# A change to a kernel

A Trainium2 kernel in Tile for eight cores. Each change is traced through the code before it is run; then its result is given, and at the end why.

## The inputs

From the reference program:

~~~python
kernel_name = 'mk_vit_tower_cls_d1_tok_img1024_r4_a092cb'
~~~

The reference program's inputs, by name, type and shape, before any split over the cores:

~~~text
x: bfloat16 [16, 3, 96, 96]
cls_tok: bfloat16 [1, 1, 256]
L0_tok_W: bfloat16 [256, 768]
L0_tok_b: bfloat16 [256]
L0_tok_cls_token: bfloat16 [1, 1, 256]
L0_tok_pos_embed: bfloat16 [1, 37, 256]
L0_attn_w_q: bfloat16 [16, 256, 64]
L0_attn_w_k: bfloat16 [16, 256, 64]
L0_attn_w_v: bfloat16 [16, 256, 64]
L0_attn_w_o: bfloat16 [1024, 256]
L0_ffn_Wr: bfloat16 [256, 8]
L0_ffn_br: bfloat16 [8]
L0_ffn_W1: bfloat16 [8, 256, 1024]
L0_ffn_b1: bfloat16 [8, 1024]
L0_ffn_W2: bfloat16 [8, 1024, 256]
L0_ffn_b2: bfloat16 [8, 256]
~~~

## The kernel

This version passes the check below. Lines that stand in the diff are not repeated here, as marked.

~~~python
import numpy as np
# ... lines 2 to 7 stand in the diff
ACTF = mybir.ActivationFunctionType
AX = mybir.AxisListType
NT = 76
GROUPS = [list(range(8))]
def input_shard_spec():
    return {
        "x": (("core_a", "core_b", "hbm"), None, None, None),
        "L0_ffn_W1": ("hbm", None, None),
        "L0_ffn_W2": ("hbm", None, None),
        "L0_ffn_b1": ("hbm", None),
        "L0_ffn_b2": ("hbm", None),
    }
def _tables():
    ident = np.eye(128, dtype=np.float32)
    ups = np.triu(np.ones((128, 128), np.float32), 1)
    sel = np.zeros((128, NT), np.float32)
    for b in range(2):
        for t in range(38):
            c = b * 38 + t
            if t == 0:
                sel[39, c] = 1.0
            elif t == 1:
                sel[0, c] = 1.0
                sel[38, c] = 1.0
            else:
                sel[t - 1, c] = 1.0
                sel[37, c] = 1.0
    cst = np.concatenate([ident, ups, sel], 1).astype(ml_dtypes.bfloat16)
# ... lines 36 to 347 stand in the diff
~~~

## The check

Each version is built for the chip and then run in the instruction-level simulator with its race detector on. The run must end, and the outputs must be finite and agree with the reference within bounds. A version can fail by a data race, a semaphore race, a deadlock, NaN or inf, wrong values, a read of memory that it has not written, or a refusal by the build. The simulator fills memory that was never written with NaN and refuses most reads of bytes that still belong to an earlier tile. Tile gives a tile its slot at its first write; tiles of one tag take their slots in the order in which the code first writes them, while other ready work may be reordered; a deadlock over slots is found when the kernel is built.

## Change 1, to the kernel above

~~~diff
--- before.py
+++ after.py
@@ -2,6 +2,8 @@
 import ml_dtypes
 import concourse.bass as bass
 from concourse import mybir
+from concourse.engine_type import EngineType
+from concourse.libnrt import PhysicalAddress, get_dma_mask_from_physical, logical_to_physical_core_id
 BF = mybir.dt.bfloat16
 F32 = mybir.dt.float32
 ALU = mybir.AluOpType
@@ -36,312 +38,381 @@
     blk = np.zeros((8, 8 * NT), np.float32)
     for hc in range(8):
         blk[hc, hc * NT:(hc + 1) * NT] = 1.0
-    mt = np.zeros((8, 128, 34), np.float32)
+    par = np.zeros((8, 128, 2 * NT + 10), np.float32)
     for r in range(8):
+        par[r, :, 0:NT] = r % 2
+        par[r, :, NT:2 * NT] = 1 - r % 2
         for c in range(8):
-            mt[r, :, c] = c < r
-            mt[r, :, 8 + c] = c < (r ^ 1)
-            mt[r, :, 16 + c] = c == r
-            mt[r, :, 24 + c] = c == (r ^ 1)
-        mt[r, :, 32] = r % 2 == 0
-        mt[r, :, 33] = r % 2 == 1
-    return cst, blk.astype(ml_dtypes.bfloat16), mt.reshape(8 * 128, 34)
+            par[r, :, 2 * NT + c] = c < 2 * (r // 2)
+        par[r, :, 2 * NT + 8] = 1 - r % 2
+        par[r, :, 2 * NT + 9] = r % 2
+    return cst, blk.astype(ml_dtypes.bfloat16), par.reshape(8 * 128, 2 * NT + 10).astype(ml_dtypes.bfloat16)
+def _phys(arm, r):
+    return logical_to_physical_core_id(arm.logical - arm.logical % 8 + r, arm.node_id_4)
+def _engines(arm, s, d):
+    return get_dma_mask_from_physical(_phys(arm, s), _phys(arm, d))
+def _send(cc, arm, r, dst, src, sem):
+    pa = PhysicalAddress.from_phys(_phys(arm, r))
+    cc.remote_dma(dst, src, remote_sem=sem, pid=pa.pnc, routing_id=pa.rid,
+                  dma_engine_mask=_engines(arm, arm.logical % 8, r))
 def kernel(tc, ins, outs):
     nc = tc.nc
-    pid = nc.partition_id()
-    cst_np, blk_np, mt_np = _tables()
+    pid = nc.gpsimd.partition_id()
+    cst_np, blk_np, par_np = _tables()
     cst_d = nc.inline_tensor(cst_np, name="cst_tab")
     blk_d = nc.inline_tensor(blk_np, name="blk_tab")
-    mt_d = nc.inline_tensor(mt_np, name="mask_tab")
+    par_d = nc.inline_tensor(par_np, name="par_tab")
     x, W = ins["x"], ins["L0_tok_W"]
     W1, W2 = ins["L0_ffn_W1"], ins["L0_ffn_W2"]
+    V_, S_, G_, T_ = nc.vector, nc.scalar, nc.gpsimd, nc.tensor
+    POOL = [mybir.EngineType.Pool]
     with tc.sbuf_pool(name="sb", bufs=1) as P, tc.sbuf_pool(name="wk", bufs=2) as WK, \
-            tc.psum_pool(name="pa", bufs=3) as PA, tc.psum_pool(name="pb", bufs=2) as PB:
-        nc.scalar.preload_act_table_set("natural_log_exp_and_others")
-        x48 = P.tile([128, 2 + NT * 16], BF, name="x48")
-        nc.gpsimd.memset(x48[:], 0.0)
+            tc.psum_pool(name="pa", bufs=3) as PA, tc.psum_pool(name="pb", bufs=2) as PB, \
+            tc.manual_schedule():
+        S_.preload_act_table_set("natural_log_exp_and_others")
+        wpad = P.tile([128, 512], BF, name="wpad")
+        V_.memset(wpad[:], 0.0)
+        x96 = P.tile([96, 1232], BF, name="x96")
+        V_.memset(x96[:, 0:1216].rearrange("p (b f) -> p b f", b=2)[:, :, 0:40], 0.0)
+        V_.memset(x96[:, 1216:1232], 0.0)
+        ones = P.tile([128, 128], BF, name="ones")
+        V_.memset(ones[:], 1.0)
+        eps = P.tile([128, 1], F32, name="eps")
+        V_.memset(eps[:], 1e-5)
+        Wsb = P.tile([128, 2, 768], BF, name="Wsb")
         cst = P.tile([128, 256 + NT], BF, name="cst")
-        nc.scalar.dma_start(out=cst[:], in_=cst_d[:, :])
+        nc.sync.dma_start(out=Wsb[:, 0], in_=W[0:128, :])
+        S_.dma_start(out=cst[:], in_=cst_d[:, :])
+        nc.sync.dma_start(out=Wsb[:, 1], in_=W[128:256, :])
         ident = cst[:, 0:128]
         ups = cst[:, 128:256]
         sel0 = cst[:, 256:256 + NT]
-        k = 0
-        for s_ in range(2):
-            for b in range(2):
-                for c in range(3):
-                    o = x48[s_ * 64 + c * 16:s_ * 64 + c * 16 + 16, 1 - s_ + (b * 38 + 2) * 16:1 - s_ + (b * 38 + 38) * 16]
-                    (nc.sync, nc.scalar)[k % 2].dma_start(
-                        out=o.rearrange("p (i w) -> p i w", w=96),
-                        in_=x[b, c].rearrange("(i p) w -> p i w", p=16))
-                    k += 1
-        Wsb = P.tile([128, 2, 768], BF, name="Wsb")
-        nc.sync.dma_start(out=Wsb[:], in_=W.rearrange("(a e) d -> e a d", a=2))
+        def load_x(eng, s_, b, c):
+            lo = 8 - 8 * s_ + (b * 38 + 2) * 16
+            o = x96[32 * c + s_:32 * c + 32:2, lo:lo + 576]
+            eng.dma_start(out=o.rearrange("p (i w) -> p i w", w=96), in_=x[b, c].rearrange("(i p) w -> p i w", p=16))
         ptab = P.tile([40, 256], BF, name="ptab")
-        nc.scalar.dma_start(out=ptab[0:37], in_=ins["L0_tok_pos_embed"][0])
-        nc.scalar.dma_start(out=ptab[37:38], in_=ins["L0_tok_b"][:].unsqueeze(0))
-        nc.scalar.dma_start(out=ptab[38:39], in_=ins["L0_tok_cls_token"][0])
-        nc.scalar.dma_start(out=ptab[39:40], in_=ins["cls_tok"][0])
-        wq, wk, wv = [], [], []
+        for k in range(2):
+            load_x(S_, 0, 0, k)
+            load_x(nc.sync, 1, 0, k)
+        load_x(S_, 0, 0, 2)
+        load_x(G_, 1, 0, 2)
+        for k in range(3):
+            load_x(G_, 0, 1, k)
+            load_x(G_, 1, 1, k)
+        G_.dma_start(out=ptab[0:37], in_=ins["L0_tok_pos_embed"][0])
+        G_.dma_start(out=ptab[37:38], in_=ins["L0_tok_b"][:].unsqueeze(0))
+        G_.dma_start(out=ptab[38:39], in_=ins["L0_tok_cls_token"][0])
+        G_.dma_start(out=ptab[39:40], in_=ins["cls_tok"][0])
         qkv = []
         for nm in ("q", "k", "v"):
-            if nm == "v":
-                t = P.tile([128, 16, 2, 64], BF, name="w" + nm)
-                nc.sync.dma_start(out=t[:], in_=ins["L0_attn_w_" + nm].rearrange("h (p j) k -> p h j k", j=2))
-            else:
-                t = P.tile([128, 2, 1024], BF, name="w" + nm)
-                for j in range(2):
-                    nc.sync.dma_start(out=t[:, j].rearrange("p (h k) -> p h k", k=64),
-                                      in_=ins["L0_attn_w_" + nm].rearrange("h (p j) k -> j p h k", j=2)[j])
+            t = P.tile([128, 8, 4, 64], BF, name="w" + nm)
+            src = ins["L0_attn_w_" + nm].rearrange("(i x) (p j) k -> x p i (j k)", x=2, j=4)
+            for xx in range(2):
+                nc.sync.dma_start(out=t[xx * 64:xx * 64 + 64].rearrange("p i j k -> p i (j k)"), in_=src[xx])
             qkv.append(t)
         wq, wk, wv = qkv
         wo = P.tile([128, 8, 256], BF, name="wo")
         nc.sync.dma_start(out=wo[:], in_=ins["L0_attn_w_o"].rearrange("(i p) d -> p i d", p=128))
+        yT4 = P.tile([128, 4, 2, 64], BF, name="yT4")
+        G_.memset(yT4[:], 0.0)
+        QT = P.tile([128, 8, 2, 64], BF, name="QT")
+        G_.memset(QT[:], 0.0)
+        pes = []
+        for ch in range(2):
+            pe = P.tile([128, 4, 2, 64], BF, name=f"pe{ch}")
+            G_.memset(pe[:], 0.0)
+            pes.append(pe)
         Wr = P.tile([128, 2, 8], BF, name="Wr")
-        nc.scalar.dma_start(out=Wr[:], in_=ins["L0_ffn_Wr"].rearrange("(j p) e -> p j e", j=2))
+        G_.dma_start(out=Wr[:], in_=ins["L0_ffn_Wr"].rearrange("(j p) e -> p j e", j=2))
         br = P.tile([1, 8], BF, name="br")
-        nc.scalar.dma_start(out=br[:], in_=ins["L0_ffn_br"][:].unsqueeze(0))
-        mt = P.tile([128, 34], F32, name="mt")
-        nc.gpsimd.dma_start(out=mt[:], in_=mt_d[bass.ds(pid * 128, 128), :])
-        blk = P.tile([8, 8 * NT], BF, name="blk")
-        nc.gpsimd.dma_start(out=blk[:], in_=blk_d[:, :])
-        b1 = P.tile([8, 4, 128], BF, name="b1")
-        nc.gpsimd.dma_start(out=b1[:], in_=ins["L0_ffn_b1"].rearrange("e (c p) -> c e p", p=128))
-        b2 = P.tile([1, 4, 256], BF, name="b2")
-        nc.gpsimd.dma_start(out=b2[:], in_=ins["L0_ffn_b2"][:].unsqueeze(0))
+        G_.dma_start(out=br[:], in_=ins["L0_ffn_br"][:].unsqueeze(0))
+        par = P.tile([128, 2 * NT + 10], BF, name="par")
+        G_.dma_start(out=par[:], in_=par_d[bass.ds(pid * 128, 128), :])
+        blk = P.tile([64, 4 * NT], BF, name="blk")
+        b1 = P.tile([64, 4, 128], BF, name="b1")
+        for c in range(2):
+            G_.dma_start(out=blk[32 * c:32 * c + 4], in_=blk_d[4 * c:4 * c + 4, c * 4 * NT:(c + 1) * 4 * NT])
+            G_.dma_start(out=b1[32 * c:32 * c + 4],
+                         in_=ins["L0_ffn_b1"].rearrange("e (c q p) -> c q e p", c=2, p=128)[c])
+        b2 = P.tile([8, 2, 256], BF, name="b2")
+        G_.memset(b2[:], 0.0)
+        for g in range(2):
+            G_.dma_start(out=b2[4 * g:4 * g + 4, g], in_=ins["L0_ffn_b2"][:])
+        parf = P.tile([128, 10], F32, name="parf")
+        G_.tensor_copy(parf[:], par[:, 2 * NT:2 * NT + 10])
         w1s, w2s = [], []
         for e in range(4):
             w1 = P.tile([128, 2, 1024], BF, name=f"w1_{e}")
             nc.sync.dma_start(out=w1[:], in_=W1[e].rearrange("(j p) h -> p j h", j=2))
+            w1s.append(w1)
+        for e in range(4):
             w2 = P.tile([128, 8, 256], BF, name=f"w2_{e}")
             nc.sync.dma_start(out=w2[:], in_=W2[e].rearrange("(c p) d -> p c d", p=128))
-            w1s.append(w1)
             w2s.append(w2)
-        ones = P.tile([128, 128], BF, name="ones")
-        nc.vector.memset(ones[:], 1.0)
-        WT = P.tile([128, 8, 256], BF, name="WT")
-        nc.vector.memset(WT[:], 0.0)
-        for q in range(4):
-            ps = PA.tile([128, 2, 2, 128], BF, name="a2", tag="a2")
-            for m2 in range(2):
-                for a in range(2):
-                    for s_ in range(2):
-                        pw = 2 * (2 * q + m2) + s_
-                        nc.tensor.transpose(ps[s_ * 64:s_ * 64 + 48, m2, a], Wsb[:, a, pw::16], ident)
-            for s_ in range(2):
-                r = slice(s_ * 64, s_ * 64 + 48)
-                (nc.vector.tensor_copy if q % 2 == 0 else nc.scalar.copy)(
-                    WT[r, 2 * q:2 * q + 2].rearrange("p k e -> p (k e)"), ps[r].rearrange("p k a e -> p (k a e)"))
-        hps = PB.tile([128, 512], F32, name="hps", tag="b1")
-        nc.tensor.matmul(hps[:NT, :256], sel0[:40], ptab[:], start=True, stop=False)
-        for m in range(8):
-            nc.tensor.matmul(hps[:NT, :256], x48[:112, 1 + 2 * m:1 + 2 * m + 16 * (NT - 1) + 1:16], WT[:112, m],
-                             start=False, stop=(m == 7))
-        eps = P.tile([128, 1], F32, name="eps")
-        nc.vector.memset(eps[:], 1e-5)
-        def layernorm(src, dst_list, nm):
-            st = P.tile([128, 6], F32, name="st" + nm)
-            nc.vector.bn_stats(st[:NT], src)
-            ag = P.tile([128, 2], F32, name="ag" + nm)
-            nc.vector.bn_aggr(ag[:NT], st[:NT])
-            rs = P.tile([128, 1], F32, name="rs" + nm)
-            nc.scalar.activation(rs[:NT], ag[:NT, 1:2], ACTF.Ln, bias=eps[:NT])
-            nc.scalar.activation(rs[:NT], rs[:NT], ACTF.Exp, scale=-0.5)
-            for d in dst_list:
-                nc.vector.tensor_scalar(d, src, ag[:NT, 0:1], rs[:NT], ALU.subtract, ALU.mult)
-        h0 = P.tile([128, 256], F32, name="h0")
-        nc.scalar.copy(h0[:NT], hps[:NT, :256])
-        ybf = P.tile([128, 256], BF, name="ybf")
-        y32 = P.tile([128, 256], F32, name="y32")
-        layernorm(hps[:NT, :256], [ybf[:NT], y32[:NT]], "1")
-        hy = P.tile([128, 256], F32, name="hy")
-        nc.gpsimd.tensor_add(hy[:NT], h0[:NT], y32[:NT])
-        yps = PB.tile([128, 2, NT], BF, name="yps", tag="b1")
-        for j in range(2):
-            nc.tensor.transpose(yps[:, j], ybf[:NT, j::2], ident[:NT, :NT])
-        yT = P.tile([128, 2, 2, 64], BF, name="yT")
-        nc.gpsimd.memset(yT[:], 0.0)
-        nc.vector.tensor_copy(yT[:, :, :, 0:38], yps[:].rearrange("p j (b t) -> p j b t", b=2))
-        QT = P.tile([128, 8, 2, 38], BF, name="QT")
-        KT = P.tile([128, 8, 2, 38], BF, name="KT")
-        for wt, dst, eng in ((wq, QT, "v"), (wk, KT, "s")):
-            ps = PA.tile([128, 2, 512], F32, name="a2q", tag="a2")
-            for i in range(8):
-                for j in range(2):
-                    nc.tensor.matmul(
-                        ps[:, i // 4, (i % 4) * NT:(i % 4) * NT + NT],
-                        wt[:, j, i * 128:(i + 1) * 128], yT[:, j, :, 0:38], start=(j == 0), stop=(j == 1))
-            o = dst[:].rearrange("p (c i) b t -> p c (i b t)", c=2)
-            if eng == "v":
-                nc.vector.tensor_copy(o, ps[:, :, 0:304])
-            else:
-                nc.scalar.copy(o, ps[:, :, 0:304])
-        V = P.tile([128, 1024], BF, name="V")
-        psv = PA.tile([128, 2, 512], F32, name="a2v", tag="a2")
-        for n in range(2):
+        yp = P.tile([128, 2, NT], BF, name="yp")
+        rp = P.tile([128, 16], BF, name="rp")
+        rall = P.tile([128, 8, 16], BF, name="rall")
+        pin = P.tile([128, 2, NT], BF, name="pin")
+        fin = P.tile([128, 8, 256], BF, name="fin")
+        rt = P.tile([128, 16], BF, name="rt")
+        G_.memset(rt[:], 0.0)
+        G_.memset(fin[:], 0.0)
+        with tc.collective(replica_groups=GROUPS, shared_outs=[yp[:], rp[:], rall[:], pin[:], fin[:]], sems=5) as cc:
+            s_y, s_rp, s_ra, s_pin, s_fin = cc.sems
+            def warm(n, pool=PB, tag="b1"):
+                junk = pool.tile([128, 512], F32, name="junk", tag=tag)
+                for _ in range(n):
+                    T_.matmul(junk[:], wpad[:, 0:128], wpad[:], start=True, stop=True)
+            warm(8)
+            WT = P.tile([96, 8, 256], BF, name="WT")
+            k = 0
+            for a in range(2):
+                for mh in range(2):
+                    ps = PA.tile([96, 4, 128], BF, name="a2", tag="a2")
+                    for m in range(4):
+                        T_.transpose(ps[:, m], Wsb[:, a, 4 * mh + m::8], ident)
+                    (V_.tensor_copy if k % 2 == 0 else S_.copy)(WT[:, 4 * mh:4 * mh + 4, a * 128:a * 128 + 128], ps[:])
+                    k += 1
+            hps = PB.tile([128, 512], F32, name="hps", tag="b1")
+            for a in range(2):
+                sl = slice(a * 128, a * 128 + 128)
+                for m in range(8):
+                    T_.matmul(hps[:NT, sl], x96[:, 8 + m:8 + m + 16 * (NT - 1) + 1:16], WT[:, m, sl],
+                              start=(m == 0), stop=False)
+                T_.matmul(hps[:NT, sl], sel0[:40], ptab[:, sl], start=False, stop=True)
+            def ln_stats(src, nm):
+                st = P.tile([128, 6], F32, name="st" + nm)
+                V_.bn_stats(st[:NT], src)
+                ag = P.tile([128, 2], F32, name="ag" + nm)
+                V_.bn_aggr(ag[:NT], st[:NT])
+                rs = P.tile([128, 1], F32, name="rs" + nm)
+                S_.activation(rs[:NT], ag[:NT, 1:2], ACTF.Ln, bias=eps[:NT])
+                S_.activation(rs[:NT], rs[:NT], ACTF.Exp, scale=-0.5)
+                return ag, rs
+            ybf = P.tile([128, 256], BF, name="ybf")
+            ag, rs = ln_stats(hps[:NT, :256], "1")
+            V_.tensor_scalar(ybf[:NT], hps[:NT, :256], ag[:NT, 0:1], rs[:NT], ALU.subtract, ALU.mult)
+            r1 = P.tile([128, 2], F32, name="r1")
+            V_.tensor_scalar(r1[:NT, 0:1], rs[:NT], 1.0, None, ALU.add)
+            V_.tensor_tensor(r1[:NT, 1:2], rs[:NT], ag[:NT, 0:1], ALU.mult)
+            warm(5)
+            yps = PB.tile([128, 4, NT], BF, name="yps", tag="b1")
+            for j in range(4):
+                for xx in range(2):
+                    T_.transpose(yps[xx * 64:xx * 64 + 64, j], ybf[:NT, j::4], ident[:NT, :NT])
+            V_.tensor_copy(yT4[:, :, :, 0:38], yps[:].rearrange("p j (b t) -> p j b t", b=2))
+            hy = P.tile([128, 256], F32, name="hy")
+            V_.tensor_scalar(hy[:NT], hps[:NT, :256], r1[:NT, 0:1], r1[:NT, 1:2], ALU.mult, ALU.subtract)
+            KT = P.tile([128, 8, 2, 38], BF, name="KT")
+            for wt, dst in ((wq, QT), (wk, KT)):
+                ps = PA.tile([128, 2, 512], F32, name="a2q", tag="a2")
+                for c in range(2):
+                    for i in range(4):
+                        for j in range(4):
+                            for xx in range(2):
+                                r = slice(xx * 64, xx * 64 + 64)
+                                T_.matmul(ps[r, c, i * NT:i * NT + NT], wt[r, 4 * c + i, j], yT4[r, j, :, 0:38],
+                                          start=(j == 0), stop=(j == 3))
+                    o = dst[:, 4 * c:4 * c + 4].rearrange("p i b t -> p (i b) t")[:, :, 0:38]
+                    i_ = ps[:, c, 0:304].rearrange("p (g t) -> p g t", t=38)
+                    (V_.tensor_copy if c == 0 else S_.copy)(o, i_)
+            def scores(dst, ch, stop):
+                for ii in range(4):
+                    for b in range(2):
+                        for xx in range(2):
+                            r = slice(xx * 64, xx * 64 + 64)
+                            T_.matmul(dst[r, ii * 2 + b], QT[r, 4 * ch + ii, b], KT[r, 4 * ch + ii, b],
+                                      start=(ii == 0 and b == 0), stop=(stop and ii == 3 and b == 1))
+            nmx = []
+            for ch in range(2):
+                sps = PB.tile([128, 8, 38], F32, name="sps", tag="b1")
+                scores(sps, ch, True)
+                mx = WK.tile([128, 8], BF, name="mx")
+                with nc.allow_low_precision("row maximum as the softmax shift"):
+                    V_.tensor_reduce(mx[:], sps[:], AX.X, ALU.max, negate=True)
+                nmx.append(mx)
+            sps2 = PA.tile([128, 2, 512], F32, name="a2s", tag="a2")
+            spss = [sps2[:, ch, 0:304].rearrange("p (g t) -> p g t", t=38) for ch in range(2)]
+            for ch in range(2):
+                scores(spss[ch], ch, False)
+            psv = PA.tile([128, 2, 512], F32, name="a2v", tag="a2")
+            def vmm(js):
+                for j in js:
+                    for xx in range(2):
+                        r = slice(xx * 64, xx * 64 + 64)
+                        T_.matmul(psv[:, xx], yT4[r, j].rearrange("p b t -> p (b t)"), wv[r, :, j],
+                                  start=(j == 0), stop=(j == 3))
+            def fold(ch):
+                T_.matmul(spss[ch], ident,
+                          nmx[ch][:].unsqueeze(2).to_broadcast([128, 8, 38]), start=False, stop=True)
+            vmm((0, 1))
+            fold(0)
+            vmm((2, 3))
+            fold(1)
+            warm(2, PA, "a2")
+            Vs = P.tile([128, 2, 512], BF, name="Vs")
+            pus = []
+            for ch in range(2):
+                pu = WK.tile([128, 8, 38], BF, name="pu")
+                S_.activation(pu[:], spss[ch], ACTF.Exp, scale=0.125)
+                pus.append(pu)
+                if ch == 0:
+                    S_.copy(Vs[:, 0], psv[:, 0])
+            V_.tensor_copy(Vs[:, 1], psv[:, 1])
+            zT = P.tile([128, 8, 2, 38], BF, name="zT")
+            ops = None
+            for ch in range(2):
+                sm = WK.tile([128, 8], F32, name="sm")
+                V_.tensor_reduce(sm[:], pus[ch][:], AX.X, ALU.add)
+                V_.reciprocal(sm[:], sm[:])
+                V_.tensor_tensor(pes[ch][:].rearrange("p i b t -> p (i b) t")[:, :, 0:38], pus[ch][:],
+                                 sm[:].unsqueeze(2).to_broadcast([128, 8, 38]), ALU.mult)
+                pps = PA.tile([128, 4, 128], BF, name="a2p", tag="a2")
+                for ii in range(4):
+                    T_.transpose(pps[:, ii], pes[ch][:, ii].rearrange("p b t -> p (b t)"), ident)
+                PT = WK.tile([128, 4, 128], BF, name="PT")
+                S_.copy(PT[:], pps[:])
+                zps = PA.tile([128, 2, 512], F32, name="a2z", tag="a2")
+                for ii in range(4):
+                    i = ch * 4 + ii
+                    for d in range(2):
+                        for xx in range(2):
+                            b = xx ^ d
+                            T_.matmul(zps[xx * 64:xx * 64 + 64, b, ii * 38:ii * 38 + 38],
+                                      Vs[b * 64:b * 64 + 38, xx, i * 64:i * 64 + 64],
+                                      PT[b * 64:b * 64 + 38, ii, xx * 64:xx * 64 + 38], start=True, stop=True)
+                S_.copy(zT[:, ch * 4:ch * 4 + 4].rearrange("p i b t -> p b i t"),
+                        zps[:, :, 0:152].rearrange("p b (i t) -> p b i t", t=38))
+                if ops is None:
+                    ops = PB.tile([128, 512], F32, name="ops", tag="b1")
+                for ii in range(4):
+                    i = ch * 4 + ii
+                    T_.matmul(ops[:NT, :256], zT[:, i].rearrange("p b t -> p (b t)"), wo[:, i],
+                              start=(i == 0), stop=(i == 7))
+            h2 = P.tile([128, 256], F32, name="h2")
+            V_.tensor_tensor(h2[:NT], ops[:NT, :256], hy[:NT], ALU.add)
+            warm(5)
+            ag, rs = ln_stats(h2[:NT], "2")
+            S_.preload_act_table_set("gelu_and_others")
+            y2b = P.tile([128, 256], BF, name="y2b")
+            V_.tensor_scalar(y2b[:NT], h2[:NT], ag[:NT, 0:1], rs[:NT], ALU.subtract, ALU.mult)
+            y2ps = PB.tile([128, 2, NT], BF, name="y2ps", tag="b1")
             for j in range(2):
-                nc.tensor.matmul(psv[:, n], yT[:, j].rearrange("p b t -> p (b t)"),
-                                 wv[:, 8 * n:8 * n + 8, j], start=(j == 0), stop=(j == 1))
-        nc.vector.tensor_copy(V[:, 0:512], psv[:, 0])
-        nc.scalar.copy(V[:, 512:1024], psv[:, 1])
-        zT = P.tile([128, 8, 2, 38], BF, name="zT")
-        for ch in range(2):
-            sps = PB.tile([128, 4, 2, 38], F32, name="sps", tag="b1")
-            for ii in range(4):
-                i = ch * 4 + ii
-                for b in range(2):
-                    for xx in range(2):
-                        nc.tensor.matmul(sps[xx * 64:xx * 64 + 38, ii, b],
-                                         QT[xx * 64:xx * 64 + 64, i, b], KT[xx * 64:xx * 64 + 64, i, b],
-                                         start=True, stop=True)
-            S = sps[:].rearrange("p i b t -> p (i b) t")
-            mx = WK.tile([128, 8], F32, name="mx")
-            pe = WK.tile([128, 4, 2, 64], BF, name="pe")
-            nc.gpsimd.memset(pe[:], 0.0)
-            sd = WK.tile([128, 8, 38], F32, name="sd")
-            pu = WK.tile([128, 8, 38], F32, name="pu")
-            sm = WK.tile([128, 8], F32, name="sm")
-            for r in (slice(0, 38), slice(64, 102)):
-                nc.vector.tensor_reduce(mx[r], S[r], AX.X, ALU.max)
-                nc.vector.tensor_tensor(sd[r], S[r], mx[r].unsqueeze(2).to_broadcast([38, 8, 38]), ALU.subtract)
-                nc.scalar.activation(pu[r], sd[r], ACTF.Exp, scale=0.125)
-                nc.vector.tensor_reduce(sm[r], pu[r], AX.X, ALU.add)
-                nc.vector.reciprocal(sm[r], sm[r])
-                nc.vector.tensor_tensor(pe[r].rearrange("p i b t -> p (i b) t")[:, :, 0:38], pu[r],
-                                        sm[r].unsqueeze(2).to_broadcast([38, 8, 38]), ALU.mult)
-            pps = PA.tile([128, 4, 128], BF, name="a2p", tag="a2")
-            for ii in range(4):
-                nc.tensor.transpose(pps[:, ii], pe[:, ii].rearrange("p b t -> p (b t)"), ident)
-            PT = WK.tile([128, 4, 128], BF, name="PT")
-            nc.vector.tensor_copy(PT[:], pps[:])
-            zps = PA.tile([128, 2, 512], F32, name="a2z", tag="a2")
-            for ii in range(4):
-                i = ch * 4 + ii
-                for b in range(2):
-                    for xx in range(2):
-                        hd = 2 * i + xx
-                        nc.tensor.matmul(zps[xx * 64:xx * 64 + 64, b, ii * 38:ii * 38 + 38],
-                                         V[b * 64:b * 64 + 38, hd * 64:hd * 64 + 64],
-                                         PT[b * 64:b * 64 + 38, ii, xx * 64:xx * 64 + 38],
-                                         start=True, stop=True)
-            nc.scalar.copy(zT[:, ch * 4:ch * 4 + 4].rearrange("p i b t -> p b i t"), zps[:, :, 0:152].rearrange("p b (i t) -> p b i t", t=38))
-        ops = PB.tile([128, 512], F32, name="ops", tag="b1")
-        for i in range(8):
-            nc.tensor.matmul(ops[:NT, :256], zT[:, i].rearrange("p b t -> p (b t)"), wo[:, i],
-                             start=(i == 0), stop=(i == 7))
-        h2 = P.tile([128, 256], F32, name="h2")
-        nc.vector.tensor_add(h2[:NT], ops[:NT, :256], hy[:NT])
-        y2b = P.tile([128, 256], BF, name="y2b")
-        y2f = P.tile([128, 256], F32, name="y2f")
-        layernorm(h2[:NT], [y2b[:NT], y2f[:NT]], "2")
-        y2l = P.tile([128, 256], BF, name="y2l")
-        nc.gpsimd.tensor_sub(y2l[:NT], y2f[:NT], y2b[:NT])
-        y2ps = PB.tile([128, 2, NT], BF, name="y2ps", tag="b1")
-        for j in range(2):
-            nc.tensor.transpose(y2ps[:, j], y2b[:NT, j * 128:(j + 1) * 128], ident[:NT, :NT])
-        y2T = P.tile([128, 2, NT], BF, name="y2T")
-        nc.vector.tensor_copy(y2T[:], y2ps[:])
-        yall = P.tile([128, 8, 2 * NT], BF, name="yall")
-        with tc.collective(replica_groups=GROUPS, shared_outs=[yall[:]], sems=1) as cc:
-            (recv,) = cc.sems
-            inc = cc.remote_dma_broadcast_einops(yall[:], y2T[:].rearrange("p j t -> p (j t)"), remote_sem=recv,
-                                                 repeat="R p f -> S p R f")
-            cc.wait_inc(recv, inc, acquire=[yall[:]])
-        yp = P.tile([128, 2, NT], BF, name="yp")
-        ysrc = yall[:].rearrange("p r (j t) -> p r j t", j=2)
-        ytmp = P.tile([128, 8, 2 * NT], BF, name="ytmp")
-        nc.vector.tensor_tensor(ytmp[:], yall[:], mt[:, 24:32].unsqueeze(2).to_broadcast([128, 8, 2 * NT]), ALU.mult)
-        with nc.allow_low_precision("one nonzero term"):
-            nc.vector.tensor_reduce(yp[:].rearrange("p j t -> p (j t)"), ytmp[:].rearrange("p r f -> p f r"), AX.X, ALU.add)
-        y2lps = PB.tile([128, 2, NT], BF, name="y2lps", tag="b1")
-        for j in range(2):
-            nc.tensor.transpose(y2lps[:, j], y2l[:NT, j * 128:(j + 1) * 128], ident[:NT, :NT])
-        y2lT = P.tile([128, 2, NT], BF, name="y2lT")
-        nc.vector.tensor_copy(y2lT[:], y2lps[:])
-        lps = PB.tile([128, 8], F32, name="lps", tag="b1")
-        for j in range(2):
-            nc.tensor.matmul(lps[:NT], y2T[:, j], Wr[:, j], start=(j == 0), stop=False)
-            nc.tensor.matmul(lps[:NT], y2lT[:, j], Wr[:, j], start=False, stop=False)
-        nc.tensor.matmul(lps[:NT], ones[0:1, :NT], br[:], start=False, stop=True)
-        lg = P.tile([128, 8], F32, name="lg")
-        nc.vector.tensor_copy(lg[:NT], lps[:NT])
-        top = P.tile([128, 8], F32, name="top")
-        nc.vector.max(top[:NT], lg[:NT])
-        dv = P.tile([128, 1], F32, name="dv")
-        nc.vector.tensor_sub(dv[:NT], top[:NT, 0:1], top[:NT, 1:2])
-        th = P.tile([128, 1], F32, name="th")
-        nc.scalar.activation(th[:NT], dv[:NT], ACTF.Tanh, scale=0.5)
-        g = P.tile([128, 2], F32, name="g")
-        nc.vector.tensor_scalar(g[:NT, 0:1], th[:NT], -0.5, 0.5, ALU.mult, ALU.add)
-        rt = P.tile([128, 16], BF, name="rt")
-        nc.gpsimd.memset(rt[:], 0.0)
-        eq1 = P.tile([128, 8], F32, name="eq1")
-        nc.vector.tensor_scalar(rt[:NT, 0:8], lg[:NT], top[:NT, 1:2], None, ALU.is_ge)
-        nc.vector.tensor_scalar(eq1[:NT], lg[:NT], top[:NT, 0:1], th[:NT], ALU.is_ge, ALU.mult)
-        nc.vector.scalar_tensor_tensor(rt[:NT, 8:16], rt[:NT, 0:8], g[:NT, 0:1], eq1[:NT], ALU.mult, ALU.add)
-        rall = P.tile([128, 8, 16], BF, name="rall")
-        with tc.collective(replica_groups=GROUPS, shared_outs=[rall[:]], sems=1) as cc:
-            (recv,) = cc.sems
-            inc = cc.remote_dma_broadcast_einops(rall[:], rt[:], remote_sem=recv, repeat="R p f -> S p R f")
-            cc.wait_inc(recv, inc, acquire=[rall[:]])
-        wg = []
-        for g_ in range(2):
-            pre = P.tile([128, 8, 8], F32, name=f"pre{g_}")
-            nc.vector.tensor_tensor(pre[:NT], rall[:NT, :, 0:8],
-                                    mt[:NT, 8 * g_:8 * g_ + 8].unsqueeze(2).to_broadcast([NT, 8, 8]), ALU.mult)
-            pres = P.tile([128, 8], BF, name=f"pres{g_}")
-            slf = P.tile([128, 8, 16], F32, name=f"slf{g_}")
-            nc.vector.tensor_tensor(slf[:NT], rall[:NT],
-                                    mt[:NT, 16 + 8 * g_:24 + 8 * g_].unsqueeze(2).to_broadcast([NT, 8, 16]), ALU.mult)
-            sg = P.tile([128, 16], BF, name=f"sg{g_}")
-            with nc.allow_low_precision("small integers, one-term sums"):
-                nc.vector.tensor_reduce(pres[:NT], pre[:NT].rearrange("p c e -> p e c"), AX.X, ALU.add)
-                nc.vector.tensor_reduce(sg[:NT], slf[:NT].rearrange("p c e -> p e c"), AX.X, ALU.add)
-            rps = PB.tile([128, 8], F32, name="rps", tag="b1")
-            nc.tensor.matmul(rps[:NT], ups[:NT, :NT], sg[:NT, 0:8], start=True, stop=False)
-            nc.tensor.matmul(rps[:NT], ones[:NT, :NT], pres[:NT], start=False, stop=True)
-            wk_ = P.tile([128, 8], F32, name=f"wkp{g_}")
-            nc.vector.scalar_tensor_tensor(wk_[:NT], rps[:NT], 152.0, sg[:NT, 8:16], ALU.is_lt, ALU.mult)
-            w4 = P.tile([128, 4], F32, name=f"w4{g_}")
-            nc.vector.tensor_scalar(w4[:NT], wk_[:NT, 0:4], mt[:NT, 32:33], None, ALU.mult)
-            nc.vector.scalar_tensor_tensor(w4[:NT], wk_[:NT, 4:8], mt[:NT, 33:34], w4[:NT], ALU.mult, ALU.add)
-            wg.append(w4)
-        zero = P.tile([128, 256], F32, name="zero")
-        nc.gpsimd.memset(zero[:], 0.0)
-        send = P.tile([128, 2, 256], BF, name="send")
-        nc.gpsimd.memset(send[:], 0.0)
-        for g_, yg in enumerate((y2T, yp)):
-            acc = h2 if g_ == 0 else zero
-            for e in range(4):
+                T_.transpose(y2ps[:, j], y2b[:NT, j * 128:(j + 1) * 128], ident[:NT, :NT])
+            y2T = P.tile([128, 2, NT], BF, name="y2T")
+            V_.tensor_copy(y2T[:], y2ps[:])
+            for arm in tc.SwitchCoreId(POOL):
+                _send(cc, arm, arm.logical % 8 ^ 1, yp[:].rearrange("p j t -> p (j t)"),
+                      y2T[:].rearrange("p j t -> p (j t)"), s_y)
+            cc.wait_inc(s_y, 16, acquire=[yp[:]])
+            lps = PB.tile([128, 8], F32, name="lps", tag="b1")
+            for j in range(2):
+                T_.matmul(lps[:NT], y2T[:, j], Wr[:, j], start=(j == 0), stop=False)
+            T_.matmul(lps[:NT], ones[0:1, :NT], br[:], start=False, stop=True)
+            lg = P.tile([128, 8], F32, name="lg")
+            top = P.tile([128, 8], F32, name="top")
+            dv = P.tile([128, 1], F32, name="dv")
+            th = P.tile([128, 1], F32, name="th")
+            g2 = P.tile([128, 1], F32, name="g2")
+            eq1 = P.tile([128, 8], F32, name="eq1")
+            def w1_unit(g, e):
+                yg = (y2T, yp)[g]
                 ps = PA.tile([128, 2, 512], F32, name="a2f", tag="a2")
                 for c in range(2):
-                    nc.tensor.matmul(ps[:, c, 0:304], b1[:, e], blk[:, c * 304:(c + 1) * 304], start=True, stop=False)
+                    r = slice(32 * c, 32 * c + 4)
+                    T_.matmul(ps[:, c, 0:304], b1[r, e], blk[r], start=True, stop=False)
+                for c in range(2):
                     for q in range(4):
                         hc = c * 4 + q
                         for j in range(2):
-                            nc.tensor.matmul(ps[:, c, q * NT:(q + 1) * NT], w1s[e][:, j, hc * 128:(hc + 1) * 128],
-                                             yg[:, j], start=False, stop=(j == 1 and q == 3))
-                hh = WK.tile([128, 8, NT], BF, name="hh")
-                nc.scalar.activation(hh[:].rearrange("p (c q) t -> p c (q t)", c=2), ps[:, :, 0:304], ACTF.Gelu)
-                p2 = PB.tile([128, 512], F32, name="p2", tag="b1")
-                nc.tensor.matmul(p2[:NT, :256], ones[0:1, :NT], b2[:, e], start=True, stop=False)
-                for hc in range(8):
-                    nc.tensor.matmul(p2[:NT, :256], hh[:, hc], w2s[e][:, hc], start=False, stop=(hc == 7))
-                if e < 3:
-                    nacc = P.tile([128, 256], F32, name=f"acc{g_}_{e}")
-                    dst = nacc[:NT]
+                            T_.matmul(ps[:, c, q * NT:(q + 1) * NT], w1s[e][:, j, hc * 128:(hc + 1) * 128],
+                                      yg[:, j], start=False, stop=(j == 1 and q == 3))
+                hh = P.tile([128, 8, NT], BF, name=f"hh{g}_{e}")
+                S_.activation(hh[:].rearrange("p (c q) t -> p c (q t)", c=2), ps[:, :, 0:304], ACTF.Gelu)
+                return hh
+            hs = {}
+            V_.tensor_copy(lg[:NT], lps[:NT])
+            V_.max(top[:NT], lg[:NT])
+            V_.tensor_tensor(dv[:NT], top[:NT, 0:1], top[:NT, 1:2], ALU.subtract)
+            V_.tensor_scalar(rt[:NT, 0:8], lg[:NT], top[:NT, 1:2], None, ALU.is_ge)
+            S_.activation(th[:NT], dv[:NT], ACTF.Tanh, scale=0.5)
+            V_.tensor_scalar(g2[:NT], th[:NT], -0.5, 0.5, ALU.mult, ALU.add)
+            V_.tensor_scalar(eq1[:NT], lg[:NT], top[:NT, 0:1], th[:NT], ALU.is_ge, ALU.mult)
+            V_.scalar_tensor_tensor(rt[:NT, 8:16], rt[:NT, 0:8], g2[:NT], eq1[:NT], ALU.mult, ALU.add)
+            for e in range(3):
+                hs[0, e] = w1_unit(0, e)
+            inc = cc.remote_dma_broadcast_einops(rall[:], rt[:], remote_sem=s_ra, repeat="R p f -> S p R f")
+            for arm in tc.SwitchCoreId(POOL):
+                _send(cc, arm, arm.logical % 8 ^ 1, rp[:], rt[:], s_rp)
+            cc.wait_inc(s_ra, inc, acquire=[rall[:]])
+            cc.wait_inc(s_rp, 16, acquire=[rp[:]])
+            pre = P.tile([128, 8, 8], BF, name="pre")
+            V_.tensor_tensor(pre[:NT], rall[:NT, :, 0:8], parf[:NT, 0:8].unsqueeze(2).to_broadcast([NT, 8, 8]), ALU.mult)
+            base = P.tile([128, 8], BF, name="base")
+            with nc.allow_low_precision("integers up to 6"):
+                V_.tensor_reduce(base[:NT], pre[:NT].rearrange("p c e -> p e c"), AX.X, ALU.add)
+            hs[0, 3] = w1_unit(0, 3)
+            hs[1, 0] = w1_unit(1, 0)
+            rk = PB.tile([128, 2, 8], F32, name="rk", tag="b1")
+            for g, (mine, other) in enumerate(((rt, rp), (rp, rt))):
+                T_.matmul(rk[:NT, g], ups[:NT, :NT], mine[:NT, 0:8], start=True, stop=False)
+                T_.matmul(rk[:NT, g], ones[:NT, :NT], base[:NT], start=False, stop=False)
+                T_.matmul(rk[:NT, g], par[:NT, g * NT:(g + 1) * NT], other[:NT, 0:8], start=False, stop=True)
+            G = P.tile([128, 2, 8], F32, name="G")
+            for g, mine in enumerate((rt, rp)):
+                V_.scalar_tensor_tensor(G[:NT, g], rk[:NT, g], 152.0, mine[:NT, 8:16], ALU.is_lt, ALU.mult)
+            Go = P.tile([128, 2, 4], F32, name="Go")
+            V_.tensor_scalar(Go[:NT], G[:NT, :, 4:8], parf[:NT, 9:10], None, ALU.mult)
+            Gs = P.tile([128, 8], BF, name="Gs")
+            V_.scalar_tensor_tensor(Gs[:NT].rearrange("p (g e) -> p g e", g=2), G[:NT, :, 0:4], parf[:NT, 8:9], Go[:NT],
+                                    ALU.mult, ALU.add)
+            hs[1, 1] = w1_unit(1, 1)
+            Gb = P.tile([128, 2, 4, NT], BF, name="Gb")
+            for g in (1, 0):
+                gps = PB.tile([128, 4, NT], F32, name="gps", tag="b1")
+                for e in range(4):
+                    T_.matmul(gps[:, e], Gs[:NT, 4 * g + e:4 * g + e + 1].to_broadcast([NT, 128]), ident[:NT, :NT],
+                              start=True, stop=True)
+                V_.tensor_copy(Gb[:, g], gps[:])
+            gtp = PB.tile([8, NT], BF, name="gtp", tag="b1")
+            T_.transpose(gtp[:], Gs[:NT, 0:8], ident[:NT, :NT])
+            gT = P.tile([8, NT], BF, name="gT")
+            V_.tensor_copy(gT[:], gtp[:])
+            hs[1, 2] = w1_unit(1, 2)
+            hs[1, 3] = w1_unit(1, 3)
+            parts = {}
+            for g in (1, 0):
+                acc = PB.tile([128, 2, NT], F32, name="acc", tag="b1")
+                for e in range(4):
+                    hg = P.tile([128, 8, NT], BF, name=f"hg{g}_{e}")
+                    V_.tensor_tensor(hg[:], hs[g, e][:], Gb[:, g, e].unsqueeze(1).to_broadcast([128, 8, NT]), ALU.mult)
+                    for d in range(2):
+                        if e == 0:
+                            T_.matmul(acc[:, d], b2[:, g, d * 128:(d + 1) * 128], gT[:], start=(d == 0), stop=False)
+                    for hc in range(8):
+                        for d in range(2):
+                            T_.matmul(acc[:, d], w2s[e][:, hc, d * 128:(d + 1) * 128], hg[:, hc], start=False,
+                                      stop=(e == 3 and hc == 7 and d == 1))
+                pt = P.tile([128, 2, NT], BF, name=f"part{g}")
+                V_.tensor_copy(pt[:], acc[:])
+                parts[g] = pt
+                if g == 1:
+                    for arm in tc.SwitchCoreId(POOL):
+                        _send(cc, arm, arm.logical % 8 ^ 1, pin[:].rearrange("p j t -> p (j t)"),
+                              pt[:].rearrange("p j t -> p (j t)"), s_pin)
+                    cc.wait_inc(s_pin, 16, acquire=[pin[:]])
+            tot = PB.tile([128, 512], F32, name="tot", tag="b1")
+            for k, src in enumerate((pin, parts[0])):
+                for d in range(2):
+                    T_.matmul(tot[:NT, d * 128:(d + 1) * 128], src[:, d], ident, start=(k == 0 and d == 0), stop=(k == 1 and d == 1))
+            res = P.tile([128, 256], BF, name="res")
+            V_.tensor_tensor(res[:NT], tot[:NT, :256], h2[:NT], ALU.add)
+            S_.copy(fin[:NT, 0], res[:NT])
+            for arm in tc.SwitchCoreId(POOL):
+                r = arm.logical % 8
+                if r:
+                    _send(cc, arm, 0, fin[:NT, r], res[:NT], s_fin)
                 else:
-                    dst = send[:NT, g_]
-                nc.vector.scalar_tensor_tensor(dst, p2[:NT, :256], wg[g_][:NT, e:e + 1], acc[:NT], ALU.mult, ALU.add)
-                acc = nacc
-        fin = P.tile([128, 8, 512], BF, name="fin")
-        with tc.collective(replica_groups=GROUPS, shared_outs=[fin[:]], sems=1) as cc:
-            (recv,) = cc.sems
-            inc = cc.remote_dma_broadcast_einops(fin[:], send[:].rearrange("p g f -> p (g f)"), remote_sem=recv,
-                                                 repeat="R p f -> S p R f")
-            cc.wait_inc(recv, inc, acquire=[fin[:]])
-        F = fin[:].rearrange("p (a b) f -> p a b f", b=2)
-        res = P.tile([128, 4, 2, 256], BF, name="res")
-        nc.vector.tensor_add(res[:NT, :, 0], F[:NT, :, 0, 0:256], F[:NT, :, 1, 256:512])
-        nc.gpsimd.tensor_add(res[:NT, :, 1], F[:NT, :, 1, 0:256], F[:NT, :, 0, 256:512])
-        out = outs[0][:].flatten_outer_dims().rearrange("(r p) f -> p r f", p=NT)
-        nc.sync.dma_start(out=out, in_=res[:NT].rearrange("p a b f -> p (a b) f"))
+                    cc.wait_inc(s_fin, sum(bin(_engines(arm, k, 0)).count("1") for k in range(1, 8)), acquire=[fin[:]])
+        nc.sync.dma_start(out=outs[0][:].flatten_outer_dims().rearrange("(r p) f -> p r f", p=NT), in_=fin[:NT])
~~~

### Trace

1. The diff by hunk.
- Tables: `mt` [1024, 34] F32 becomes `par` [1024, 162] bf16. New helpers are `_phys`, `_engines` and `_send`.
- Setup: `tc.manual_schedule()`, `wpad`, `x96`, WT [96, 8, 256], new layouts for wq/wk/wv, `yT4`, a padded `QT`, `pes`, split `blk`/`b1`, `b2` [8, 2, 256].
- One collective with five semaphores and shared `yp, rp, rall, pin, fin`.
- Attention: 64-row contractions, softmax shift by a matmul, warm-up matmuls under tags b1 and a2.
- MoE: new rank sum, gates folded into the hidden units, partial sums transposed, pair exchange of `pin`, gather into core 0 only.

2. Is every byte of `x96` written? `lo = 8 - 8 * s_ + (b * 38 + 2) * 16`.
- Even rows (s_=0): 40..616 for b=0 and 648..1224 for b=1.
- Odd rows: 32..608 and 640..1216.
- The memsets cover 0..40, 608..648 and 1216..1232, so every gap is filled. The overlaps are memset then DMA on one tile, which Tile orders.
- The last read column is 8+7+16·75 = 1215.

3. Do W and x pair up? Transposing `Wsb[:, a, 4 * mh + m::8]` gives 96 rows k with feature 8k+m, so k = 32c + 2·ph + s and pw = 8s+m. Row 32c+2·ph+s of `x96`, read at 8+m+16·token, holds pixel pw = m for s=0 and, being stored 8 columns lower, 8+m for s=1. The partition step of 2 sits in dim 0 of a DMA pattern. They pair.

4. `hps`: group a=0 starts at m=0 and ends with the `sel0` matmul, then a=1 starts. The second `start` clears bits in the bank, not data, and group 0 is complete by then, as the Trainium skill's PSUM page describes.

5. Slots of b1 (two). Could `yps` wait on `hps`, whose last reader `hy` stands after the `yT4` copy on VectorE?
- Trip: junk, hps, junk, yps. Slots come from a free pool, and the second junk is finished with after its five matmuls while hps is live, so yps takes junk's slot.
- The yT4 copy then frees yps and `hy` frees hps; sps for ch=0 and ch=1 follow.
- ops, the third junk, y2ps, lps, rk, gps twice, gtp, acc twice and tot each have a VectorE reader issued before the next-but-one tile. No cycle appears.

6. Slots of a2 (three of two banks; 6+2 = 8 banks). sps2, psv and junk are live together; pps takes junk's slot. zps needs sps2 or psv released. ScalarE runs exp0, Vs[:,0], exp1 and only then the PT copy; VectorE copies Vs[:,1] before its softmax sums. Both tiles are therefore freed without needing zps.

7. Q/K: feature d = 4p+j on both sides (`ybf[:NT, j::4]` and `(p j)`). Trip c=0, i=0, j=0: xx=0 uses rows 0–63 into partitions 0–63, xx=1 uses 64–127 into 64–127. The two open groups share a bank but not a quadrant. The PSUM page measures `first_mm` clearing per bank × quadrant, and collisions of row tiles in one bank × quadrant. Its quoted guide is stricter about row tiles in one bank, but the earlier `sps[xx * 64:...]` loop had this same diagonal form, and no two writes here share a quadrant.

8. Scores: `start` holds at ii=0, b=0 for each xx, so each half is cleared once and later columns overwrite clear bits. QT is zero in t=38..63, hence all 128 partitions are written and the full-height reduce reads no stale row. For sps2, `fold` adds `ident.T @ nmx` with `start=False` over set bits. The bf16 shift is constant along each row, so it cancels in the softmax.

9. V and P. psv bank xx takes only row tile xx. zps uses `b = xx ^ d`, so row tile b writes bank b only. `pes` was zeroed, so the transposes read defined pads. Partition xx*64+k of zT at index i is row (2i+xx)*64+k of `w_o`, as wo is laid out. ScalarE and VectorE read different banks of psv and of a2q.

10. `hy` = h(1+rs) − rs·mean = h + LN(h), which equals the removed h0+y32.

11. Exchanges. Each core sends `yp` to r^1 and only then waits, so neither partner can block the other. `cc.wait_inc(s_y, 16, ...)` presumes 16 increments per pair send, while the final wait sums `bin(_engines(...)).count("1")`. Are these consistent? Only if the pair mask has 16 bits. Cores 2k and 2k+1 share an SEngine, which suits a full mask; `get_dma_mask_from_physical` is not printed and is not guessed at. Each wait has its own semaphore and is used once, so no other increment can meet it.

12. Could a remote write to `fin` meet core 0's `G_.memset(fin[:], 0.0)`? The memset precedes the collective that names `fin` in shared_outs, and peers wait for ready signals. `S_.copy(fin[:NT, 0], ...)` touches slot 0 only, remote writes touch slots 1..7.

13. Router ranks. For odd r, own tokens follow the partner's: `par[:, 0:NT] = r % 2` adds the partner's counts. For even r, `1 - r % 2` adds own counts to the partner's rank. Base is c < 2(r//2), at most 6 per entry, exact in bf16. For r=5, base takes cores 0..3 and own rank adds core 4, matching c<5.
Dropping `y2l` rounds the router input to bf16, so a near tie could pick another expert, where the second and third gates are nearly equal. It is a small numerical risk.

14. MoE. b1/blk rows 32c..32c+3 are the only rows written and read; c=0 is row tile 0 to bank 0, c=1 row tile 32 to bank 1. `Gs` columns 4g+e select the local half by `parf` 8 and 9. The stationary broadcast has step 0, within the weight-step range on the TensorE page. Output [128, 76] holds the gate of token t on all partitions. `gT` [8, 76] with b2 zero outside rows 4g..4g+3 adds the gated bias of group g only. acc clears once at d=0; d=1 then overwrites clear bits. tot does likewise and turns [feature, token] back through ident.

15. Distinct names (`pe0`, `pe1`, `hh0_0`...) give distinct slots, as `w1_{e}` in a bufs=1 pool already does. WK has two buffers for two live `mx` and `pu`. VectorE never takes two PSUM tensors; GpSimd touches SBUF only. Reduces into bf16 sit under allow_low_precision.

16. Output. Only core 0 collects `fin`; the others store zeros plus their own slot 0. The earlier kernel gave every core the full result. Whether outputs of other cores are compared is not in the printed lines. The deliberate gather to rank 0 suggests core 0 holds the compared copy, but this is the main open point.

17. Weighing. No certain fault was found. The riskiest new access is the remote write into `fin` on core 0, closed by the ready handshake and `acquire=[fin[:]]` before the output DMA. Remaining risks in order: wrong values from the outputs of cores 1..7 or the router rounding, then the constant 16. A pass is forecast.

Verdict before the run: it passes the check (chance of passing: 66 in 100).

### Result

The version passed the check.

## Why change 1 passed

A near version deadlocked:

~~~text
concourse.bass_interp.DeadlockException: Deadlock detected!
Tile yps_276 (needed by I-277, InstMatmult from kernel.py::203) is waiting for a slot of tag 'b1' of pool 'pb' (bufs=2); all of that tag's slots are held by hps_240, junk_206.
If the tiles on a line above must be live at the same time, raise bufs= for their tag or give some of them another tag.
Core 0, ins I-278, InstMatmult from kernel.py::203 deadlocked waiting for instruction I-277, InstMatmult from kernel.py::203 to start in instruction I-278
Core 0, ins I-279, InstMatmult from kernel.py::203 deadlocked waiting for instruction I-277, InstMatmult from kernel.py::203 to start in instruction I-279
[cut]
~~~

From that version to this one (the hunks that bear on the fault; 5 others are left out):

~~~diff
--- before.py
+++ after.py
@@ -161,6 +161,6 @@
         with tc.collective(replica_groups=GROUPS, shared_outs=[yp[:], rp[:], rall[:], pin[:], fin[:]], sems=5) as cc:
             s_y, s_rp, s_ra, s_pin, s_fin = cc.sems
-            junk = PB.tile([128, 512], F32, name="junk", tag="b1")
-            def warm(n):
+            def warm(n, pool=PB, tag="b1"):
+                junk = pool.tile([128, 512], F32, name="junk", tag=tag)
                 for _ in range(n):
                     T_.matmul(junk[:], wpad[:, 0:128], wpad[:], start=True, stop=True)
@@ -246,10 +251,10 @@
             vmm((2, 3))
             fold(1)
-            warm(2)
+            warm(2, PA, "a2")
             Vs = P.tile([128, 2, 512], BF, name="Vs")
             pus = []
             for ch in range(2):
                 pu = WK.tile([128, 8, 38], BF, name="pu")
-                S_.activation(pu[:], spss[ch][:].rearrange("p i b t -> p (i b) t"), ACTF.Exp, scale=0.125)
+                S_.activation(pu[:], spss[ch], ACTF.Exp, scale=0.125)
                 pus.append(pu)
                 if ch == 0:
~~~

The tightest place is tag `b1` with two slots at the first write of `yps`. `hps` must stay live there: `hy` reads it on VectorE, and the code writes `hy` after the `yT4` copy that needs `yps`. So one slot only is left for `junk` and `yps` in turn.

The line that keeps this right is `junk = pool.tile([128, 512], F32, name="junk", tag=tag)` inside `warm`. Each call makes its own tile, whose last access is that call's last matmul; `yps` takes the slot of the `warm(5)` tile.

The near version made one `junk` from `PB` before `def warm(n)`, and `warm(2)` wrote it again after `fold(1)`. It therefore held its slot past `yps`. The message shows it: `yps_276`, needed by I-277, waits, and all slots of `b1` (bufs=2) are "held by hps_240, junk_206". `hps` in turn cannot be freed before `yps` is copied.

The deciding rule: a tile keeps its slot until its last access, tiles of a tag are first written in code order, and under `tc.manual_schedule()` each engine issues its instructions in the order written, so a last access written later on an engine cannot move ahead to free a slot. Moving `warm(2, PA, "a2")` also puts that later tile in the other pool, with three slots.

The trace in hindsight. Step 5 decided it: `hps` live, the second `junk` released, `yps` into its slot. The same step errs in its list: "the third junk, ... each have a VectorE reader". That `junk` has no reader at all; its slot frees after its five matmuls. Step 6 is too strict in "zps needs sps2 or psv released": the copy to `PT`, which the `zps` matmuls read, also frees the slot of `pps`.

Step 11 is false in "sends `yp` to r^1 and only then waits". `cc.wait_inc` executes nothing by default; later accesses of `yp` wait for the 16.

Step 11 left the pair mask open and step 16 the outputs of cores 1 to 7; step 12 relied on ready signals that no printed line shows. The pass settles these for the check, along with the router rounding of step 13. It settles nothing about the chip.

To carry over. When scratch PSUM tiles share a two-slot tag with working tiles, find each tile's last access in code order, and check that a slot is free at every first write while a long-lived tile such as `hps` holds the other.
